# A change to a kernel

A Trainium2 kernel in raw Bass. Each change is traced through the code before it is run; then its result is given, and at the end why.

## The inputs

The reference program's inputs, by name, type and shape:

~~~text
x: float32 [32, 128, 256]
ctx_1024: float32 [32, 128, 256]
mask_BxSxS2_bk1: bool [32, 128, 128]
mask_SxS2_bk0: bool [128, 128]
L0_attn_Wq: float32 [256, 256]
L0_attn_bq: float32 [256]
L0_attn_Wk: float32 [256, 256]
L0_attn_bk: float32 [256]
L0_attn_Wv: float32 [256, 256]
L0_attn_bv: float32 [256]
L0_attn_Wo: float32 [256, 256]
L0_attn_bo: float32 [256]
L0_ffn_w_gate: float32 [704, 256]
L0_ffn_w_up: float32 [704, 256]
L0_ffn_w_down: float32 [256, 704]
L1_attn_ln1_g: float32 [256]
L1_attn_ln1_b: float32 [256]
L1_attn_ln2_g: float32 [256]
L1_attn_ln2_b: float32 [256]
L1_attn_Wqkv: float32 [256, 768]
L1_attn_Wo: float32 [256, 256]
L1_attn_W1: float32 [256, 1024]
L1_attn_b1: float32 [1024]
L1_attn_W2: float32 [1024, 256]
L1_attn_b2: float32 [256]
L1_xattn_wq: float32 [256, 256]
L1_xattn_bq: float32 [256]
L1_xattn_wk: float32 [256, 256]
L1_xattn_bk: float32 [256]
L1_xattn_wv: float32 [256, 256]
L1_xattn_bv: float32 [256]
L1_xattn_wo: float32 [256, 256]
L1_xattn_bo: float32 [256]
L1_ffn_w_gate: float32 [768, 256]
L1_ffn_w_up: float32 [768, 256]
L1_ffn_w_down: float32 [256, 768]
~~~

## The kernel

This version passes the check below. Parts that the changes do not touch are left out, as marked.

~~~python
from contextlib import ExitStack
import numpy as np
import concourse.bass as bass
from concourse import mybir
F32 = mybir.dt.float32
F16 = mybir.dt.float16
BF16 = mybir.dt.bfloat16
U32 = mybir.dt.uint32
U8 = mybir.dt.uint8
ALU = mybir.AluOpType
ACT = mybir.ActivationFunctionType
AX = mybir.AxisListType
P = 128
D = 256
KD = D // P
HEADS = 16
DH = D // HEADS
SLOT = 32
PER = P // SLOT
QUADS = HEADS // PER
GROUP = P // DH
NB = 32
STREAMS = 2
ITER = NB // STREAMS
# ... lines 25 to 27 left out
FG = 1024
FGC = FG // P
F8 = 768
F8C = F8 // P
EPS = 1e-5
Q_SCALE = DH ** -0.5
MASK_ADD = -10000.0
MASK_OUT = -float(2 ** 100)
ROUND = 1.5 * 2 ** 23
ROUND4 = 1.5 * 2 ** 22
TIES_DOWN = 1.0 - 2.0 ** -24
QMAX16 = 32767.0
TINY = 1e-12
ATTENTION = dict(stats=1, scale=1, xn=1, xT_ps=1, xT=1, qk_ps=1, qT=1, kT=1, kbd=1, kbd_hi=1, v=1, s_ps=4, shift=4,
                 prob=4, pT_ps=4, pT=4, o_ps=1, oT=1, otok_ps=1, o=1, onT_ps=1, onT=1, out_ps=1, x_new=1)
COUNTS = {
    "self": dict(ATTENTION, xbias=1),
    "cross": dict(ATTENTION, maskf=1, kbd=0, kbd_hi=0, kT=0, xT_ps=0, xT=0, onT_ps=0, onT=0, out_ps=0),
    "ffn4": dict(stats=1, scale=1, xn=1, xT_ps=1, xT=1, gu_ps=1, act=1, h=1, hT_ps=1, hT=1, out_ps=1, x_new=1),
    "rope": dict(ATTENTION, stats=2, scale=2, kT=0, qkrot=1, qkT_ps=1),
    "gelu": dict(stats=1, scale=1, xn=1, xT_ps=1, xT=1, hT_ps=2, hT=1, out_ps=1, xbias=1, x_new=1),
    "cross2": dict(ATTENTION, xbias=1),
    "q_in": dict(stats=1, scale=1),
    "q_up": dict(xn=1, xT_ps=1, xT=1, gu_ps=1, act=1, mx=1),
    "q_gate": dict(h=1, act=1, mx=1),
    "q_mul": dict(xload=1, gu_ps=1, act=1, mx=1),
    "q_down": dict(h=1, hT_ps=1, hT=1, out_ps=1, x_new=1),
}
ORDER = ["self", "cross", "ffn4", "rope", "gelu", "cross2", "q_in", "q_up", "q_gate", "q_mul", "q_down"]
class Signal:
    def __init__(self, name, sems, stages):
        self.name, self.sems, self.stages = name, sems, stages
    def value(self, stage, i, n):
        before = sum(ITER * COUNTS[s].get(self.name, 0) for s in self.stages[:self.stages.index(stage)])
        return i * COUNTS[stage].get(self.name, 0) + (before + n)
    def total(self, stage):
        return self.value(stage, ITER, 0)
class OwnSteps:
    def __init__(self, engine, sem):
        self.engine, self.sem, self.base, self.n = engine, sem, 0, 0
    def step(self, instruction):
        instruction.then_inc(self.sem, 1)
        self.n += 1
        return self.base + self.n
    def wait(self, value):
        self.engine.wait_ge(self.sem, value)
    def loop(self, i, each, trips=ITER):
        self.start, self.each, self.trips = self.base + self.n, each, trips
        self.base, self.n = i * each + self.start, 0
    def end(self):
        assert self.n == self.each, (self.n, self.each)
        self.base, self.n = self.start + self.trips * self.each, 0
def decoder(nc, w, out, stages=ORDER):
    ctx = ExitStack()
    with ctx:
        def sb(name, shape, dt=F32):
            return ctx.enter_context(nc.sbuf_tensor(name, shape, dt))
        def sem(name):
            return ctx.enter_context(nc.semaphore(name))
# ... lines 87 to 110 left out
        def cut(n):
            v = arena[:, at[0]:at[0] + n]
            at[0] += n
            return v
        S = [dict() for _ in range(STREAMS)]
        for s in range(STREAMS):
# ... lines 117 to 124 left out
            b["oT"], b["on"] = cut(QUADS * P), cut(D)
            b["onT"] = cut(D).rearrange("p (c t) -> p c t", c=KD)
            b["rot_a"], b["rot_b"], b["qk"] = cut(2 * D), cut(2 * D), cut(2 * D)
            b["ctxT"], b["ctx"] = cut(D).rearrange("p (c t) -> p c t", c=KD), cut(D)
# ... lines 129 to 147 left out
        w4d = y_res[:, 11:17, :]
        assert KD * 2 * F4 == 11 * D and F4C == 6
        def attention_weights(r):
            return [r[:, a * KD * D:(a + 1) * KD * D].rearrange("p (k n) -> p k n", k=KD) for a in range(4)]
        att_w = {"self": attention_weights(region[0]), "rope": attention_weights(region[1]),
                 "cross2": attention_weights(region[1])}
        w_qk2 = region[1][:, 0:2 * KD * D].rearrange("p (k n) -> p k n", k=KD)
        w_g1 = region[0][:, 0:2048].rearrange("p (k n) -> p k n", k=KD)
        w_g2 = region[0][:, 2048:4096].rearrange("p (k n) -> p k n", k=FGC)
        banks = [ctx.enter_context(nc.psum_tensor(f"banks{s}", [P, 4, 512], F32)) for s in range(STREAMS)]
# ... lines 158 to 172 left out
        def wait(eng, stage, name, s, i, n):
            eng.wait_ge(sg[name].sems[s], sg[name].value(stage, i, n))
        def raised(name, s, instruction):
            instruction.then_inc(sg[name].sems[s], 1)
        def phases(engine, phase, own=None, each=0):
            phase(0, 0, None, 0, 1)
            with engine.Fori(0, ITER - 2) as i:
                if own:
                    own.loop(i, each, ITER - 2)
                phase(1, i, i, i + 1, i + 1)
                phase(0, i + 1, i, i + 1, i + 2)
                if own:
                    own.end()
            phase(1, ITER - 2, ITER - 2, ITER - 1, ITER - 1)
            phase(0, ITER - 1, ITER - 2, ITER - 1, None)
            phase(1, ITER - 1, ITER - 1, None, None)
        has = lambda st: st in stages
        kinds = [k for k in ("self", "cross", "ffn4", "rope", "gelu", "cross2") if has(k)]
        both = range(STREAMS)
        WQ = [("g4", F4, True), ("u4", F4, True), ("d4", D, True), ("g8", F8, False), ("u8", F8, False), ("d8", D, False)]
# ... lines 193 to 202 left out
        bank = lambda k: banks[k // 4][:, k % 4, :]
# ... lines 204 to 230 left out
        def _(sp):
            for n, (name, nrow, _) in enumerate(WQ):
# ... lines 233 to 241 left out
                if n == 0:
                    sp.dma_start(x_res[:, :, :], w["x"].rearrange("b p d -> p b d")).then_inc(x_in, 16)
            if has("cross"):
                with sp.Fori(0, ITER) as i:
                    for s in both:
                        t = i * 2 + s
                        wait(sp, "cross", "s_ps", s, i, 0)
                        sp.wait_ge(consts, 5)
                        for h in range(GROUP):
# ... lines 251 to 256 left out
            if has("gelu"):
                if has("self"):
                    for s in both:
                        sp.wait_ge(sg["x_new"].sems[s], sg["x_new"].total("self"))
                sp.wait_ge(wa_in, 16 * 4)
                sp.dma_start(w_g1, w["W1"].rearrange("(k p) n -> p k n", p=P)).then_inc(wa_in, 16)
                sp.dma_start(w_g2, w["W2"].rearrange("(k p) n -> p k n", p=P)).then_inc(wa_in, 16)
            if has("cross2"):
                if has("rope"):
                    for s in both:
                        sp.wait_ge(sg["x_new"].sems[s], sg["x_new"].total("rope"))
                for dst, n in zip(att_w["cross2"], ("wq3", "wk3", "wv3", "wo3")):
                    sp.dma_start(dst, w[n].rearrange("(k p) n -> p k n", p=P)).then_inc(wb_in, 16)
                if has("gelu"):
                    for s in both:
                        sp.wait_ge(sg["x_new"].sems[s], sg["x_new"].total("gelu"))
                with sp.Fori(0, ITER) as i:
                    for s in both:
# ... lines 275 to 279 left out
            if has("q_down"):
                with sp.Fori(0, ITER) as i:
                    for s in both:
                        wait(sp, "q_down", "x_new", s, i, 1)
                        sp.dma_start(out[bass.ds(i * 2 + s, 1), :, :].rearrange("b p d -> p (b d)"),
                                     x_res[:, bass.ds(i * 2 + s, 1), :].rearrange("p b d -> p (b d)")).then_inc(stored, 16)
                sp.wait_ge(stored, 16 * NB)
            else:
                for s in both:
                    sp.wait_ge(sg["x_new"].sems[s], sg["x_new"].total(stages[-1]))
                sp.dma_start(out.rearrange("b p d -> p b d"), x_res[:, :, :]).then_inc(stored, 16)
                sp.wait_ge(stored, 16)
        @block.gpsimd
        def _(pool):
# ... lines 294 to 324 left out
            def row_scale(stage, s, i, n):
                wait(pool, stage, "stats", s, i, n)
                t = own.step(g.tensor_tensor(S[s]["ve"][:, :], S[s]["mv"][:, 1:2], eps_col[:, :], ALU.add))
                own.wait(t)
                if stage == "cross":
                    t = own.step(g.tensor_tensor(S[s]["ve"][:, :], S[s]["ve"][:, :], minus_half[:, :], ALU.pow))
                    own.wait(t)
                    raised("scale", s, g.tensor_tensor(S[s]["rstd"][:, :], S[s]["ve"][:, :], quarter[:, :], ALU.mult))
                else:
                    raised("scale", s, g.tensor_tensor(S[s]["rstd"][:, :], S[s]["ve"][:, :], minus_half[:, :], ALU.pow))
            pool.wait_ge(params_in, 16 * n_params)
            for st in stages:
                if st in ("self", "cross", "rope", "cross2"):
                    def next_rows(s, i):
                        for n in range(COUNTS[st]["stats"]):
                            row_scale(st, s, i, n + 1)
                        if st in ("self", "cross2"):
                            wait(pool, st, "xn", s, i, 1)
                            xt = x_res[:, bass.ds(i * 2 + s, 1), :].rearrange("p b d -> p (b d)")
                            raised("xbias", s, g.tensor_tensor(xt, xt, rows["bo0" if st == "self" else "bo3"][:, :], ALU.add))
                    def spread_keys(s, i):
                        if st != "cross":
                            wait(pool, st, "qT" if st == "rope" else "kT", s, i, 1)
                            raised("kbd_hi", s, g.tensor_tensor(S[s]["kbd"][:, 1], S[s]["kT"][:, 1:2, :].to_broadcast([P, GROUP, P]),
                                                                own_head[:, :].unsqueeze(2).to_broadcast([P, GROUP, P]), ALU.mult))
                    def phase(s, i, back, front, ahead):
                        if ahead is not None:
                            next_rows(s, ahead)
                        if front is not None:
                            spread_keys(1 - s, front)
                    for s in both:
                        next_rows(s, 0)
                    spread_keys(0, 0)
                    phases(pool, phase, own, 2 * {"self": 1, "cross": 2, "rope": 2, "cross2": 1}[st])
                elif st == "ffn4":
                    with pool.Fori(0, ITER) as i:
# ... lines 361 to 364 left out
                elif st == "gelu":
                    with pool.Fori(0, ITER) as i:
# ... lines 367 to 369 left out
                        for s in both:
                            wait(pool, st, "xn", s, i, 1)
                            xt, yt = (r[:, bass.ds(i * 2 + s, 1), :].rearrange("p b d -> p (b d)") for r in (x_res, y_res))
                            t = own.step(g.tensor_tensor(yt, yt, rows["b2"][:, :], ALU.add))
                            own.wait(t)
                            raised("xbias", s, g.tensor_tensor(xt, xt, yt, ALU.add))
                        own.end()
                elif st == "q_in":
# ... lines 378 to 394 left out
        def _(act):
            for dst, src in params:
                act.dma_start(dst, src).then_inc(params_in, 16)
            def copy(dst, src):
                return nc.scalar.activation(dst, src, ACT.Copy)
            for dst, n in zip(att_w["self"], ("wq0", "wk0", "wv0", "wo0")):
                act.dma_start(dst, w[n].rearrange("(k p) n -> p k n", p=P)).then_inc(wa_in, 16)
            if has("rope"):
                for dst, n in zip((w_qk2, att_w["rope"][2], att_w["rope"][3]), ("wqk2", "wv2", "wo2")):
                    act.dma_start(dst, w[n].rearrange("(k p) n -> p k n", p=P)).then_inc(wb_in, 16)
                act.dma_start(rot_cos, w["cos"]).then_inc(wb_in, 16)
                act.dma_start(rot_sin, w["sin"]).then_inc(wb_in, 16)
            for st in stages:
                if st in ("self", "cross", "rope", "cross2"):
                    def copy_xT(s, i):
                        if st == "cross":
                            wait(act, st, "qk_ps", s, i, 1)
                            raised("qT", s, copy(S[s]["qT"].rearrange("p c t -> p (c t)"), banks[s][:, 0, 0:D]))
                        else:
                            wait(act, st, "xT_ps", s, i, 1)
                            raised("xT", s, copy(S[s]["xT"].rearrange("p c t -> p (c t)"), banks[s][:, 0, 0:D]))
                    def copy_v(s, i):
                        wait(act, st, "qk_ps", s, i, 1)
                        raised("v", s, copy(S[s]["vaug"][:, :, 0:DH], banks[s][:, 0, D:2 * D].rearrange("p (h e) -> p h e", h=HEADS)))
                    def copy_qkT(s, i):
                        wait(act, st, "qkT_ps", s, i, 1)
                        raised("qT", s, copy(S[s]["qkT"], banks[s][:, 2, :]))
                    def copy_oT(s, i):
                        wait(act, st, "o_ps", s, i, 1)
                        raised("oT", s, copy(S[s]["oT"], banks[s][:, 0, :]))
                    def copy_onT(s, i):
                        if st != "cross":
                            wait(act, st, "onT_ps", s, i, 1)
                            raised("onT", s, copy(S[s]["onT"].rearrange("p c t -> p (c t)"), banks[s][:, 2, 0:D]))
                    def exponential(s, i, c):
                        wait(act, st, "shift", s, i, c + 1)
                        raised("prob", s, nc.scalar.activation(S[s]["prob"][:, c % 2], S[s]["prob"][:, c % 2], ACT.Exp))
                    def copy_pT(s, i, c):
                        wait(act, st, "pT_ps", s, i, c + 1)
                        raised("pT", s, copy(S[s]["pT"][:, c % 2].rearrange("p j t -> p (j t)"), banks[s][:, 1, :]))
                    def phase(s, i, back, front, ahead):
                        o = 1 - s
                        if back is not None:
                            copy_oT(o, back)
                        exponential(s, i, 0)
                        if front is not None:
                            copy_xT(o, front)
                        exponential(s, i, 1)
                        copy_pT(s, i, 0)
                        copy_pT(s, i, 1)
                        if back is not None:
                            copy_onT(o, back)
                        if front is not None and st == "rope":
                            copy_v(o, front)
                        exponential(s, i, 2)
                        copy_pT(s, i, 2)
                        exponential(s, i, 3)
                        copy_pT(s, i, 3)
                        if front is not None and st == "rope":
                            copy_qkT(o, front)
                    copy_xT(0, 0)
                    if st == "rope":
# ... lines 457 to 520 left out
        def _(dve):
            own = OwnSteps(dve, dve_steps)
            v = nc.vector
            def global_scales(number, which):
                own.wait(own.base + own.n)
                n = len(which)
                v.tensor_reduce(gmax[:, 0:n], amax[:, 0:n, :], AX.X, ALU.max).then_inc(g_row, 1)
                dve.wait_ge(g_all, number)
                for k, q in enumerate(which):
                    t = own.step(v.tensor_scalar(qs[:, q, 0:1], gall[:, k:k + 1], 1.0 / QMAX16, TINY, ALU.mult, ALU.max))
                    own.wait(t)
                    v.reciprocal(qs[:, q, 1:2], qs[:, q, 0:1]).then_inc(g_scale, 1)
                dve.wait_ge(g_scale, {1: 1, 2: 3, 3: 4, 4: 5}[number])
            def block_scales(src, nblk, size, amax_t, scale_t, inv_t, levels, ties):
                t = own.step(v.tensor_reduce(amax_t, src.rearrange("p (b e) -> p b e", e=size), AX.X, ALU.max,
                                             apply_absolute_value=True))
                own.wait(t)
                t = own.step(v.tensor_scalar(scale_t, amax_t, 1.0 / levels, TINY, ALU.mult, ALU.max))
                own.wait(t)
                t = own.step(v.reciprocal(inv_t, scale_t))
                own.wait(t)
                t = own.step(v.tensor_scalar(inv_t, inv_t, ties, None, ALU.mult))
                own.wait(t)
            def fp4(src, dst, y, c, scale_t, inv_t, nblk):
# ... lines 545 to 551 left out
                own.wait(t)
                t = own.step(v.tensor_tensor(y, y, c, ALU.add))
                own.wait(t)
                t = own.step(v.tensor_tensor(y, y, c, ALU.subtract))
# ... lines 556 to 558 left out
            for n, (name, nrow, is4) in enumerate(WQ):
# ... lines 560 to 574 left out
                else:
# ... lines 576 to 578 left out
                    own.wait(t)
                    t = own.step(v.tensor_scalar(y, y, ROUND, ROUND, ALU.add, ALU.subtract))
                    own.wait(t)
                    t = own.step(v.tensor_scalar(y, y, 7.0, -8.0, ALU.min, ALU.max))
# ... lines 583 to 599 left out
            def tile(r, i, s):
                return r[:, bass.ds(i * 2 + s, 1), :].rearrange("p b d -> p (b d)")
# ... lines 602 to 618 left out
            for st in stages:
                if st in ("self", "cross", "rope", "cross2"):
# ... lines 621 to 625 left out
                    def statistics(s, src):
                        own.wait(own.step(v.bn_stats(S[s]["bn"][:, :], src)))
                        v.tensor_copy(settled[:, :], S[s]["bn"][:, 0:1])
                        raised("stats", s, v.bn_aggr(S[s]["mv"][:, :], S[s]["bn"][:, :]))
                    def normalise(s, i, n, src, dst):
                        wait(dve, st, "scale", s, i, n)
                        return v.tensor_scalar(dst, src, S[s]["mv"][:, 0:1], S[s]["rstd"][:, 0:1], ALU.subtract, ALU.mult)
                    def norm_a(s, i):
                        statistics(s, tile(x_res, i, s))
                    def norm_b(s, i):
                        if st == "rope":
                            own.wait(own.step(normalise(s, i, 1, tile(x_res, i, s), tile(y_res, i, s))))
                            v.tensor_copy(settled[:, :], minus_half[:, :])
                            statistics(s, tile(y_res, i, s))
                        else:
                            raised("xn", s, normalise(s, i, 1, tile(x_res, i, s), S[s]["xn"]))
                    def norm_c(s, i):
                        if st == "rope":
                            own.wait(own.step(normalise(s, i, 2, tile(y_res, i, s), S[s]["xn"])))
                            own.wait(own.step(v.tensor_tensor(S[s]["xn"], S[s]["xn"], rows["g1"][:, :], ALU.mult)))
                            raised("xn", s, v.tensor_tensor(S[s]["xn"], S[s]["xn"], rows["b1n"][:, :], ALU.add))
                    def take_qkv(s, i):
                        b = S[s]
                        if st in ("self", "cross2"):
                            bq, bk, bv = ("bq0", "bk0", "bv0") if st == "self" else ("bq3", "bk3", "bv3")
                            wait(dve, st, "qk_ps", s, i, 1)
                            raised("kT", s, v.tensor_tensor(b["kT"], halves(banks[s][:, 1, D:2 * D]),
                                                            cols[bk][:, :].unsqueeze(2).to_broadcast([P, KD, P]), ALU.add))
                            raised("qT", s, v.scalar_tensor_tensor(b["qT"], halves(banks[s][:, 1, 0:D]), Q_SCALE,
                                                                   cols[bq][:, :].unsqueeze(2).to_broadcast([P, KD, P]),
                                                                   ALU.mult, ALU.add))
                            raised("v", s, v.tensor_tensor(b["vaug"][:, :, 0:DH], heads(banks[s][:, 0, D:2 * D]),
                                                           heads(rows[bv][:, :]), ALU.add))
                        elif st == "cross":
                            dve.wait_ge(kv_in[s], (i + 1) * (16 * (GROUP + 2)))
                            raised("maskf", s, v.tensor_scalar(b["maskf"][:, :], b["mask_u8"][:, :], MASK_ADD, None, ALU.mult))
                            raised("v", s, v.tensor_copy(b["vaug"][:, :, 0:DH], heads(b["ctx"])))
                        else:
                            wait(dve, st, "qk_ps", s, i, 1)
                            own.step(v.tensor_tensor(b["rot_a"], banks[s][:, 1, :], rot_cos, ALU.mult))
                            pairs = banks[s][:, 1, :].rearrange("p (n two) -> p n two", two=2)
                            turned = b["rot_b"].rearrange("p (n two) -> p n two", two=2)
                            own.step(v.scalar_tensor_tensor(turned[:, :, 0], pairs[:, :, 1], -1.0, rot_sin, ALU.mult, ALU.mult))
                            own.wait(own.step(v.tensor_tensor(turned[:, :, 1], pairs[:, :, 0], rot_sin, ALU.mult)))
                            raised("qkrot", s, v.tensor_tensor(b["qk"], b["rot_a"], b["rot_b"], ALU.add))
                    def spread_keys(s, i):
                        if st != "cross":
                            wait(dve, st, "qT" if st == "rope" else "kT", s, i, 1)
                            raised("kbd", s, v.tensor_tensor(S[s]["kbd"][:, 0], S[s]["kT"][:, 0:1, :].to_broadcast([P, GROUP, P]),
                                                             own_head[:, :].unsqueeze(2).to_broadcast([P, GROUP, P]), ALU.mult))
                    def row_max(s, i, c):
                        wait(dve, st, "s_ps", s, i, c + 1)
                        row_sums[c] = own.step(v.tensor_reduce(S[s]["rmax"][:, c * PER:(c + 1) * PER],
                                                               banks[s][:, 2 + c % 2, :].rearrange("p (j t) -> p j t", j=PER), AX.X, ALU.max))
                    def shift(s, i, c):
                        own.wait(row_sums[c])
                        if c >= 2:
                            wait(dve, st, "pT_ps", s, i, c - 1)
                        raised("shift", s, v.tensor_tensor(
                            S[s]["prob"][:, c % 2], banks[s][:, 2 + c % 2, :].rearrange("p (j t) -> p j t", j=PER),
                            S[s]["rmax"][:, c * PER:(c + 1) * PER].unsqueeze(2).to_broadcast([P, PER, P]), ALU.subtract))
                    def weigh(s, i):
                        wait(dve, st, "otok_ps", s, i, 1)
                        o = banks[s][:, 1, :].rearrange("p (h e) -> p h e", h=HEADS)
                        own.wait(own.step(v.reciprocal(S[s]["rden"][:, :], o[:, :, DH])))
                        raised("o", s, v.tensor_tensor(heads(S[s]["on"]), o[:, :, 0:DH],
                                                       S[s]["rden"][:, :].unsqueeze(2).to_broadcast([P, HEADS, DH]), ALU.mult))
                    def residual(s, i):
                        r = tile(y_res if st == "rope" else x_res, i, s)
                        if st == "cross":
                            wait(dve, st, "o", s, i, 1)
                            raised("x_new", s, v.tensor_tensor(r, r, S[s]["on"], ALU.add))
                            return
                        wait(dve, st, "out_ps", s, i, 1)
                        if st != "rope":
                            wait(dve, st, "xbias", s, i, 1)
                        raised("x_new", s, v.tensor_tensor(r, r, banks[s][:, 3, 0:D], ALU.add))
                    def phase(s, i, back, front, ahead):
                        o = 1 - s
                        row_max(s, i, 0)
                        shift(s, i, 0)
                        row_max(s, i, 1)
                        shift(s, i, 1)
                        if back is not None:
                            weigh(o, back)
                        if ahead is not None:
                            norm_a(s, ahead)
                        row_max(s, i, 2)
                        shift(s, i, 2)
                        if ahead is not None:
                            norm_b(s, ahead)
                        if front is not None and st == "rope":
                            take_qkv(o, front)
                        row_max(s, i, 3)
                        shift(s, i, 3)
                        if front is not None and st != "rope":
                            take_qkv(o, front)
                        if back is not None:
                            residual(o, back)
                        if front is not None:
                            spread_keys(o, front)
                        if ahead is not None:
                            norm_c(s, ahead)
                    for s in both:
                        norm_a(s, 0)
                        norm_b(s, 0)
                        norm_c(s, 0)
                    take_qkv(0, 0)
                    spread_keys(0, 0)
                    phases(dve, phase, own, {"self": 12, "cross": 12, "rope": 26, "cross2": 12}[st])
                    weigh(1, ITER - 1)
                    residual(1, ITER - 1)
                elif st == "ffn4":
                    with dve.Fori(0, ITER) as i:
                        own.loop(i, 2 + 2 * (10 + 10))
                        xs = lambda s: tile(x_res, i, s)
                        ts = [own.step(v.bn_stats(S[s]["bn"][:, :], xs(s))) for s in both]
                        own.wait(ts[1])
                        v.tensor_copy(settled[:, :], S[1]["bn"][:, 0:1])
                        for s in both:
                            raised("stats", s, v.bn_aggr(S[s]["mv"][:, :], S[s]["bn"][:, :]))
                        for s in both:
                            b = S[s]
                            wait(dve, st, "scale", s, i, 1)
                            wait(dve, st, "stats", s, i, 1)
                            t = own.step(v.tensor_scalar(b["xn"], xs(s), b["mv"][:, 0:1], b["rstd"][:, 0:1], ALU.subtract, ALU.mult))
                            own.wait(t)
                            nb = D // 16
                            block_scales(b["xn"], nb, 16, b["bmax"][:, 0:nb], b["bscale"][:, 0:nb], b["binv"][:, 0:nb], 6.0, TIES_DOWN)
                            raised("xn", s, fp4(b["xn"], b["xq"], b["q_y"][:, 0:D], b["q_c"][:, 0:D],
                                                b["bscale"][:, 0:nb], b["binv"][:, 0:nb], nb))
                        for s in both:
                            b = S[s]
                            wait(dve, st, "gu_ps", s, i, 1)
                            wait(dve, st, "act", s, i, 1)
                            halves = b["hid"].rearrange("p (b f) -> p b f", b=2)
                            t = own.step(v.tensor_tensor(halves, halves, banks[s][:, 2:4, 0:F4 // 2], ALU.mult))
                            own.wait(t)
                            nb = F4 // 16
                            block_scales(b["hid"], nb, 16, b["bmax"][:, 0:nb], b["bscale"][:, 0:nb], b["binv"][:, 0:nb], 6.0, TIES_DOWN)
                            raised("h", s, fp4(b["hid"], b["hq"], b["q_y"], b["q_c"], b["bscale"][:, 0:nb], b["binv"][:, 0:nb], nb))
                        for s in both:
                            wait(dve, st, "out_ps", s, i, 1)
                            raised("x_new", s, v.tensor_tensor(xs(s), xs(s), banks[s][:, 2, 0:D], ALU.add))
                        own.end()
                elif st == "gelu":
                    with dve.Fori(0, ITER) as i:
                        own.loop(i, 6)
                        ts = norm(st, i, 1, lambda s: tile(y_res, i, s), lambda s: S[s]["xn"], None)
                        for s in both:
                            own.wait(ts[s])
                            ts[s] = own.step(v.tensor_tensor(S[s]["xn"], S[s]["xn"], rows["g2"][:, :], ALU.mult))
                        for s in both:
                            own.wait(ts[s])
                            raised("xn", s, v.tensor_tensor(S[s]["xn"], S[s]["xn"], rows["b2n"][:, :], ALU.add))
                        for s in both:
                            wait(dve, st, "out_ps", s, i, 1)
                            wait(dve, st, "xbias", s, i, 1)
                            xt = tile(x_res, i, s)
                            raised("x_new", s, v.tensor_tensor(xt, xt, banks[s][:, 3, 0:D], ALU.add))
                        own.end()
                elif st == "q_in":
# ... lines 788 to 796 left out
                elif st == "q_up":
                    with dve.Fori(0, ITER) as i:
                        own.loop(i, 4)
                        ts = []
                        for s in both:
                            wait(dve, st, "xT_ps", s, i, 0)
                            ts.append(own.step(v.tensor_scalar(S[s]["q8x"], tile(y_res, i, s), qs[:, 0, 1:2], ROUND, ALU.mult, ALU.add)))
                        for s in both:
                            own.wait(ts[s])
# ... lines 806 to 817 left out
                elif st == "q_gate":
                    with dve.Fori(0, ITER) as i:
# ... lines 820 to 822 left out
                        for s in both:
                            ts.append(own.step(v.tensor_scalar(S[s]["q8a"], gt(s), qs[:, 1, 1:2], ROUND, ALU.mult, ALU.add)))
                        for s in both:
                            own.wait(ts[s])
                            raised("h", s, v.tensor_scalar(S[s]["q8a"], S[s]["q8a"], ROUND, qs[:, 1, 0:1], ALU.subtract, ALU.mult))
                        for s in both:
                            wait(dve, st, "act", s, i, 1)
                            ts[s] = own.step(v.tensor_scalar(S[s]["q8b"], S[s]["q8b"], 65536.0, ROUND, ALU.mult, ALU.add))
                        for s in both:
                            own.wait(ts[s])
# ... lines 833 to 843 left out
                elif st == "q_mul":
                    with dve.Fori(0, ITER) as i:
# ... lines 846 to 848 left out
                        for s in both:
                            ts.append(own.step(v.tensor_scalar(S[s]["q8b"], gt(s), qs[:, 3, 1:2], ROUND, ALU.mult, ALU.add)))
                        for s in both:
                            own.wait(ts[s])
# ... lines 853 to 866 left out
                elif st == "q_down":
                    with dve.Fori(0, ITER) as i:
# ... lines 869 to 871 left out
                        for s in both:
                            ts.append(own.step(v.tensor_scalar(S[s]["q8a"], gt(s), qs[:, 4, 1:2], ROUND, ALU.mult, ALU.add)))
                        for s in both:
                            own.wait(ts[s])
                            raised("h", s, v.tensor_scalar(S[s]["q8a"], S[s]["q8a"], ROUND, qs[:, 4, 0:1], ALU.subtract, ALU.mult))
                        for s in both:
                            wait(dve, st, "out_ps", s, i, 1)
                            xt = tile(x_res, i, s)
                            raised("x_new", s, v.tensor_tensor(xt, xt, banks[s][:, 2, 0:D], ALU.add))
                        own.end()
        @block.tensor
        def _(pe):
            mm, tr = nc.tensor.matmul, nc.tensor.transpose
            pe.wait_ge(consts, 1)
            for n in range(len(WQ)):
# ... lines 887 to 897 left out
            for st in stages:
                if st in ("self", "cross", "rope", "cross2"):
                    mask_w, idm = {"self": (None, None), "cross": (None, ident_h), "rope": (causal, ident_b),
                                   "cross2": (mask2, ident_b)}[st]
                    if st == "rope":
# ... lines 903 to 905 left out
                    def transpose_x(s, i):
                        wait(pe, st, "xn", s, i, 1)
                        for k in range(KD):
                            last = tr(banks[s][:, 0, k * P:(k + 1) * P], S[s]["xn"][:, k * P:(k + 1) * P], ident[:, :])
                        raised("qk_ps" if st == "cross" else "xT_ps", s, last)
                    def project(s, i):
                        if st == "cross":
                            return
                        b, ps = S[s], banks[s]
                        wait(pe, st, "xT", s, i, 1)
                        src = b["xT"]
                        if st == "cross2":
                            pe.wait_ge(kv_in[s], (i + 1) * 16 + (16 * (GROUP + 2) * ITER if has("cross") else 0))
                            src = b["ctxT"]
                        if st == "rope":
                            for k in range(KD):
                                mm(ps[:, 1, :], b["xT"][:, k, :], w_qk2[:, k, :], start=k == 0, stop=k == KD - 1)
                        else:
                            for a, rows_t, wt in ((0, b["xT"], att_w[st][0]), (1, src, att_w[st][1])):
                                for c in range(KD):
                                    for k in range(KD):
                                        mm(ps[:, 1, a * D + c * P:a * D + (c + 1) * P], wt[:, k, c * P:(c + 1) * P], rows_t[:, k, :],
                                           start=k == 0, stop=k == KD - 1)
                        for k in range(KD):
                            last = mm(ps[:, 0, D:2 * D], src[:, k, :], att_w[st][2][:, k, :], start=k == 0, stop=k == KD - 1)
                        raised("qk_ps", s, last)
                    def transpose_qk(s, i):
                        if st == "rope":
                            wait(pe, st, "qkrot", s, i, 1)
                            for c in range(2 * KD):
                                last = tr(banks[s][:, 2, c * P:(c + 1) * P], S[s]["qk"][:, c * P:(c + 1) * P], ident[:, :])
                            raised("qkT_ps", s, last)
                    def scores(s, i, c):
                        b, ps = S[s], banks[s]
                        if c == 0:
                            wait(pe, st, "qT", s, i, 1)
                            if st == "cross":
                                pe.wait_ge(kv_in[s], (i + 1) * (16 * (GROUP + 2)))
                                wait(pe, st, "maskf", s, i, 1)
                            else:
                                wait(pe, st, "kbd", s, i, 1)
                            wait(pe, st, "v", s, i, 1)
                        if c >= 2:
                            wait(pe, st, "shift", s, i, c - 1)
                            if c == 2 and st != "cross":
                                wait(pe, st, "kbd_hi", s, i, 1)
                        masked = st != "self"
                        half = slice(c % 2 * PER, (c % 2 + 1) * PER)
                        last = mm(ps[:, 2 + c % 2, :], b["qT"][:, c // 2, :], b["kbd"][:, c // 2, half, :].rearrange("p j t -> p (j t)"),
                                  start=True, stop=not masked)
                        if masked:
                            m = b["maskf"] if st == "cross" else mask_w
                            last = mm(ps[:, 2 + c % 2, :], idm[:, :], m[:, :].unsqueeze(1).to_broadcast([P, PER, P]),
                                      start=False, stop=True)
                        raised("s_ps", s, last)
                    def transpose_prob(s, i, c):
                        if c:
                            wait(pe, st, "pT", s, i, c)
                        wait(pe, st, "prob", s, i, c + 1)
                        for j in range(PER):
                            last = tr(banks[s][:, 1, j * P:(j + 1) * P], S[s]["prob"][:, c % 2, j, :], ident[:, :])
                        raised("pT_ps", s, last)
                    def weighted(s, i, c):
                        b, ps = S[s], banks[s]
                        wait(pe, st, "pT", s, i, c + 1)
                        for j in range(PER):
                            last = mm(ps[SLOT * j:SLOT * (j + 1), 0, c * P:(c + 1) * P], b["vaug"][:, c * PER + j, :],
                                      b["pT"][:, c % 2, j, :], start=True, stop=True)
                        if c == QUADS - 1:
                            raised("o_ps", s, last)
                    def transpose_o(s, i):
                        wait(pe, st, "oT", s, i, 1)
                        for c in range(QUADS):
                            last = tr(banks[s][:, 1, c * P:(c + 1) * P], S[s]["oT"][:, c * P:(c + 1) * P], ident[:, :])
                        raised("otok_ps", s, last)
                    def transpose_on(s, i):
                        if st != "cross":
                            wait(pe, st, "o", s, i, 1)
                            for k in range(KD):
                                last = tr(banks[s][:, 2, k * P:(k + 1) * P], S[s]["on"][:, k * P:(k + 1) * P], ident[:, :])
                            raised("onT_ps", s, last)
                    def output(s, i):
                        if st != "cross":
                            wait(pe, st, "onT", s, i, 1)
                            for k in range(KD):
                                last = mm(banks[s][:, 3, 0:D], S[s]["onT"][:, k, :], att_w[st][3][:, k, :], start=k == 0, stop=k == KD - 1)
                            raised("out_ps", s, last)
                    def phase(s, i, back, front, ahead):
                        o = 1 - s
                        scores(s, i, 1)
                        if back is not None:
                            transpose_o(o, back)
                        if front is not None:
                            transpose_x(o, front)
                        transpose_prob(s, i, 0)
                        scores(s, i, 2)
                        if back is not None:
                            transpose_on(o, back)
                        if front is not None and st == "rope":
                            project(o, front)
                        transpose_prob(s, i, 1)
                        weighted(s, i, 0)
                        scores(s, i, 3)
                        if front is not None and st != "rope":
                            project(o, front)
                        transpose_prob(s, i, 2)
                        weighted(s, i, 1)
                        if back is not None:
                            output(o, back)
                        transpose_prob(s, i, 3)
                        weighted(s, i, 2)
                        if front is not None:
                            transpose_qk(o, front)
                            scores(o, front, 0)
                        weighted(s, i, 3)
                    transpose_x(0, 0)
                    project(0, 0)
                    transpose_qk(0, 0)
                    scores(0, 0, 0)
                    phases(pe, phase)
                    transpose_o(1, ITER - 1)
                    transpose_on(1, ITER - 1)
                    output(1, ITER - 1)
                elif st == "ffn4":
                    with pe.Fori(0, ITER) as i:
                        for s in both:
                            b, ps = S[s], banks[s]
                            wait(pe, st, "xn", s, i, 1)
                            for k in range(KD):
                                last = tr(ps[:, 0, k * P:(k + 1) * P], b["xq"][:, k * P:(k + 1) * P], ident[:, :])
                            raised("xT_ps", s, last)
                        for s in both:
                            b, ps = S[s], banks[s]
                            wait(pe, st, "xT", s, i, 1)
                            for a in range(4):
                                for k in range(KD):
                                    last = mm(ps[:, a, 0:F4 // 2], b["xT"][:, k, :], w4[:, k, a * (F4 // 2):(a + 1) * (F4 // 2)],
                                              start=k == 0, stop=k == KD - 1)
                            raised("gu_ps", s, last)
                        for s in both:
                            b, ps = S[s], banks[s]
                            wait(pe, st, "h", s, i, 1)
                            for c in range(F4C):
                                n = min(P, F4 - c * P)
                                last = tr(ps[0:n, c // 4, c % 4 * P:(c % 4 + 1) * P], b["hq"][:, c * P:c * P + n], ident[:, :])
                            raised("hT_ps", s, last)
                        for s in both:
                            b, ps = S[s], banks[s]
                            wait(pe, st, "hT", s, i, 1)
                            for c in range(F4C):
                                n = min(P, F4 - c * P)
                                last = mm(ps[:, 2, 0:D], b["hT"][0:n, c, :], w4d[0:n, c, :], start=c == 0, stop=c == F4C - 1)
                            raised("out_ps", s, last)
                elif st == "gelu":
                    pe.wait_ge(wa_in, 16 * 6)
                    with pe.Fori(0, ITER) as i:
                        for s in both:
                            b, ps = S[s], banks[s]
                            wait(pe, st, "xn", s, i, 1)
                            for k in range(KD):
                                last = tr(ps[:, 0, k * P:(k + 1) * P], b["xn"][:, k * P:(k + 1) * P], ident[:, :])
                            raised("xT_ps", s, last)
                        for s in both:
                            b, ps = S[s], banks[s]
                            wait(pe, st, "xT", s, i, 1)
                            for c in range(FGC):
                                for k in range(KD):
                                    last = mm(ps[:, 1 + c // 4, c % 4 * P:(c % 4 + 1) * P], w_g1[:, k, c * P:(c + 1) * P], b["xT"][:, k, :],
                                              start=k == 0, stop=k == KD - 1)
                                if c % 4 == 3:
                                    raised("hT_ps", s, last)
                        for s in both:
                            b, ps = S[s], banks[s]
                            wait(pe, st, "hT", s, i, 1)
                            for c in range(FGC):
                                last = mm(ps[:, 3, 0:D], b["hT"][:, c, :], w_g2[:, c, :], start=c == 0, stop=c == FGC - 1)
                            raised("out_ps", s, last)
                elif st == "q_up":
                    with pe.Fori(0, ITER) as i:
                        for s in both:
# ... lines 1086 to 1090 left out
                        for s in both:
                            b, ps = S[s], banks[s]
                            wait(pe, st, "xT", s, i, 1)
                            for a in range(3):
                                for k in range(KD):
                                    last = mm(ps[:, 1 + a, :], b["q8xT"][:, k, :], w8[:, k, a * 512:(a + 1) * 512],
                                              start=k == 0, stop=k == KD - 1)
                            raised("gu_ps", s, last)
                elif st == "q_mul":
                    with pe.Fori(0, ITER) as i:
                        for s in both:
# ... lines 1102 to 1104 left out
                            for a, n in ((0, 512), (1, 256)):
                                for k in range(KD):
                                    last = mm(ps[:, 1 + a, 0:n], b["q8xT"][:, k, :], w8[:, k, F8 + a * 512:F8 + a * 512 + n],
                                              start=k == 0, stop=k == KD - 1)
                            raised("gu_ps", s, last)
                elif st == "q_down":
                    with pe.Fori(0, ITER) as i:
# ... lines 1112 to 1117 left out
                        for s in both:
                            b, ps = S[s], banks[s]
                            wait(pe, st, "hT", s, i, 1)
                            for c in range(F8C):
                                last = mm(ps[:, 2, 0:D], b["q8b"][:, c * P:(c + 1) * P], w8d[:, c, :], start=c == 0, stop=c == F8C - 1)
                            raised("out_ps", s, last)
def kernel(**inputs):
# ... lines 1125 to 1149 left out
    w = {k: nc.dram_tensor(f"in_{k}", v.shape, mybir.dt.from_np(v.dtype), kind="ExternalInput").ap() for k, v in data.items()}
    out = nc.dram_tensor("out", (NB, P, D), F32, kind="ExternalOutput").ap()
# ... lines 1152 to 1155 left out
~~~

## The check

Each version is built for the chip and then run in the instruction-level simulator with its race detector on. The run must end, and the outputs must be finite and agree with the reference within bounds. A version can fail by a data race, a semaphore race, a deadlock, NaN or inf, wrong values, a read of memory that it has not written, or a refusal by the build. The simulator fills memory that was never written with NaN and refuses most reads of bytes that still belong to an earlier tile.

## Change 1, to the kernel above

~~~diff
--- before.py
+++ after.py
@@ -720,10 +720,10 @@
                         shift(s, i, 3)
                         if front is not None and st != "rope":
                             take_qkv(o, front)
+                        if front is not None:
+                            spread_keys(o, front)
                         if back is not None:
                             residual(o, back)
-                        if front is not None:
-                            spread_keys(o, front)
                         if ahead is not None:
                             norm_c(s, ahead)
                     for s in both:
@@ -992,7 +992,8 @@
                             raised("out_ps", s, last)
                     def phase(s, i, back, front, ahead):
                         o = 1 - s
-                        scores(s, i, 1)
+                        if st != "cross":
+                            scores(s, i, 1)
                         if back is not None:
                             transpose_o(o, back)
                         if front is not None:
@@ -1009,19 +1010,23 @@
                         if front is not None and st != "rope":
                             project(o, front)
                         transpose_prob(s, i, 2)
-                        weighted(s, i, 1)
                         if back is not None:
                             output(o, back)
+                        weighted(s, i, 1)
                         transpose_prob(s, i, 3)
                         weighted(s, i, 2)
                         if front is not None:
                             transpose_qk(o, front)
                             scores(o, front, 0)
+                            if st == "cross":
+                                scores(o, front, 1)
                         weighted(s, i, 3)
                     transpose_x(0, 0)
                     project(0, 0)
                     transpose_qk(0, 0)
                     scores(0, 0, 0)
+                    if st == "cross":
+                        scores(0, 0, 1)
                     phases(pe, phase)
                     transpose_o(1, ITER - 1)
                     transpose_on(1, ITER - 1)
~~~

### Trace

1. Hunks in order.
 - DVE `phase`: `spread_keys(o, front)` now precedes `residual(o, back)`. It touches `kbd[:, 0]`, semaphore `kbd`, PSUM bank 3 of stream o and `x_new`.
 - PE `phase`, top: `scores(s, i, 1)` is skipped for cross. It touches bank 3 and `s_ps`.
 - PE middle: `output(o, back)` goes ahead of `weighted(s, i, 1)`. It touches bank 3 of o, `onT`, `out_ps`.
 - PE end: cross adds `scores(o, front, 1)` after `scores(o, front, 0)`.
 - PE prologue: cross adds `scores(0, 0, 1)`.

2. Cross counts. Prologue gives stream 0 `s_ps` 1 and 2. `phase(0, 0, None, 0, 1)` gives stream 0 3 and 4 (c = 2, 3), and stream 1 gets 1 and 2 at its end. In the middle, `phase(1, i, i, i+1, i+1)` issues c = 2, 3 for stream 1 and c = 0, 1 of tile i+1 for stream 0. The last, `phase(1, 15, 15, None, None)`, issues only c = 2, 3. Four per tile, as `s_ps=4` demands, in ascending c.

3. Does early cross `scores(o, front, 1)` overwrite bank 3 of o while it is being read? The last reader is `shift(o, back, 3)`. PE has already passed `wait(pe, st, "prob", s, i, c + 1)` for that tile with c = 3; ACT raised that after `wait(act, st, "shift", s, i, c + 1)`. The maximum over the same bank precedes the shift by `own.wait(row_sums[c])`. Cross performs no `output`, so there is no other reader within the stage. At entry from self, the stream 0 sequence is identical to the old one, c = 0 then c = 1. Stream 1 has just passed the c = 0 waits on DVE's `maskf` and `v`, raised in cross after the self tail's `residual(1, ITER - 1)` on the FIFO vector queue.

4. Are its operands present? `kbd[:, 0, half]` and `maskf` are covered by the `kv_in` and `maskf` waits in c = 0, immediately in front. SP refills after `wait(sp, "cross", "s_ps", s, i, 0)`, which is all four scores of the previous tile. The mask operand is the same one c = 0 uses. No fault here.

5. Can `output` before `weighted(s, i, 1)` hang? It waits for `onT`; ACT does `copy_onT(o, back)` after `copy_pT(s, i, 1)`, which needs only `transpose_prob(s, i, 1)`, already issued on PE. `copy_onT` needs `transpose_on`, also earlier. No cycle. Its write to bank 3 of o follows `shift(o, back, 3)` by the step 3 chain.

6. Can the DVE swap hang? In self, `spread_keys` waits for `kT`, which `take_qkv` has just raised. In rope it waits for `qT` from `copy_qkT`; that needs `transpose_qk`, which follows `transpose_prob(s, i, 3)`, fed by `shift(s, i, 3)`, already issued. None of these waits for `x_new`. It closes as no deadlock.

7. What else did the old order provide? `residual(o, back)` reads `banks[s][:, 3, 0:D]` of stream o. The next PE writer there is `scores(o, front, 1)`, to `ps[:, 2 + c % 2, :]`, bank 3, all 512 columns. Take self, `phase(1, 0, 0, 1, 1)`: o = 0, back 0, front 1. Formerly DVE ran residual(0, 0), then raised `kbd` for tile 1; PE's `scores(0, 1, 0)` waits for that `kbd`, so the residual preceded the later c = 1 write.

8. Now `kbd` of tile 1 is raised first, and the residual follows on DVE. PE then passes `scores(0, 1, 0)` (waits `qT`, `kbd`, `v`, all raised before the residual), `weighted(1, 0, 3)` (waits `pT` of stream 1), and at the top of `phase(0, 1, ...)` runs `scores(0, 1, 1)`. With c = 1 neither `if c == 0` nor `if c >= 2` adds a wait. Could `pT` imply the residual? It comes from ACT after `prob` 4, which rests on `shift(1, 0, 3)`, earlier than the residual on DVE. No.

9. So the DVE read and the PE write of stream 0's bank 3 are unordered, and the residual itself also waits for `xbias`. `x_new` has no PE wait in the printed attention code. The Trainium skill's PSUM page says a TensorE write and a VectorE read of one bank and quadrant must be kept apart, and that overlap raises a collision. The same gap recurs each trip, and in rope and cross2. Cross is exempt because its residual reads `on`.

10. Forecast: the moved cross scores and the moved `output` hold. The DVE swap drops the only edge protecting bank 3 from `scores(o, front, 1)`, first in self. Wrong values are possible by timing, but the missing order exists on every schedule, so a race report on PSUM bank 3 is expected first.

Verdict before the run: it fails with a data race (chance of passing: 4 in 100).

### Result

The version failed with a data race.

~~~text
PsumBankConflict: PSUM bank conflict (core 0): PE WRITE(banks0) and the earlier DVE READ(banks0) both use PSUM bank 3, partitions 0-31, and nothing orders them: the earlier instruction is DVE instruction #131 and engine PE is only synchronized with DVE instructions through #130.
Prior Instruction I-1925 : DVE TensorTensor out=[dt.float32@x_res_set:R[DVE_tmp_1932][[8192, 128], [1, 256]]] in=[dt.float32@x_res_set:R[DVE_tmp_1932][[8192, 128], [1, 256]], dt.float32@banks0_set+1536:[[2048, 128], [1, 256]]] op=AluOpType.add  update:S[x_new_a]++1
Current Instruction I-4089 :  PE Matmult out=[dt.float32@banks0_set+1536:[[2048, 128], [1, 512]]] in=[dt.float32@arena_set+512:[[28672, 128], [1, 512]], dt.float32@arena_set+3072:[[28672, 128], [1, 128]]] start_tensor_calc=True stop_tensor_calc=True tile_size=(128, 128) tile_position=(0, 0)  update:S[s_ps_a]++1
~~~

## Trying a fix

Steps 7 to 9 found this fault. DVE instruction #131, updating `x_new_a`, is `residual(0, 0)`; PE is synchronized only through #130, the moved `spread_keys`. The Matmult updating `s_ps_a` fits `scores(0, 1, 1)`, without a mask. Waiting there for the previous tile's `x_new` keeps the swap.

~~~diff
--- before.py
+++ after.py
@@ -994,4 +994,5 @@
                         o = 1 - s
                         if st != "cross":
+                            wait(pe, st, "x_new", s, i, 0)
                             scores(s, i, 1)
                         if back is not None:
~~~

The wait counts every `x_new` of stream s before tile i, one per tile, so bank 3 is read before `scores(s, i, 1)` writes it in self, rope and cross2. That residual needs only an earlier `output` and, outside rope, `xbias`, so no cycle forms. Cross needs none: its `maskf` wait orders the self tail. The risks are a zero-valued wait in the first stage, the added semaphore use, and an edge through `kbd` in an unprinted line. Chance of passing: 88 in 100.

The patched version passed the check.

The run confirms that the added `x_new` wait closes the gap with the swap and the other hunks kept; the patched version was not run on a chip. This is a cure. It rules out the overlap of `scores(s, i, 1)` with the previous tile's `residual`, which was the race and which the old order did not allow either, while `scores(o, front, 0)` can still run ahead of it. The same call serves self, rope and cross2. No run tested a hunk alone, so none is proven separately.

## Why change 1 failed

The deciding rule is from the Trainium skill's PSUM page: a TensorE access and a VectorE access to one bank and quadrant have to be ordered. Before the change the order came from the DVE queue, where the residual stood ahead of the instruction that raises `kbd`, and from the PE's wait for `kbd`. On a chip the two could collide, or the residual could lose its input.

The trace in hindsight. Steps 7 and 8 decided it, and both hold: the first names `scores(o, front, 1)` as the next bank 3 writer, and the second shows that the PE's waits before it rest on DVE work older than the residual. Step 4 says that SP refills after the `s_ps` wait; the cross loads after it are left out, so that step rests partly on unseen lines. The gap that step 9 names in rope and cross2 was not shown by a failing run. The patched version keeps the moved cross scores and the moved `output`, and the check accepts them there.

To carry over. When a signalling instruction is moved ahead of another on one engine's queue, list every later access on the waiting engine that relied on that signal to cover what the displaced instruction reads or writes, in PSUM or in SBUF. Here `kbd` also guarded the residual's bank. The displaced instruction's own signal, waited for before the access that conflicts with it, can restore the order and keep the move.
